# A change to a kernel

A Trainium2 kernel in Tile for eight cores. Each change is traced through the code before it is run; then its result is given, and at the end why.

## The inputs

From the reference program:

~~~python
kernel_name = 'mk_adaln_d1_jaxref_r8_bed3bb'
_drawn_inputs = setup_float32
def setup_float32(seed: int=0):
    np.random.seed(seed)
    _w = jnp.asarray
    def _L0_attn_setup():
        import math
        import jax, jax.numpy as jnp
        import numpy as np
        B, S, D, H = (2, 256, 128, 16)
        HD = D // H
        key = jax.random.key(0)
        k1, k2, k3 = jax.random.split(key, 3)
        h = jax.random.normal(k1, (B, S, D), dtype=jnp.float32)
        Wqvk = jax.random.normal(k2, (D, 3 * D), dtype=jnp.float32) * (1.0 / math.sqrt(D))
        Wo = jax.random.normal(k3, (D, D), dtype=jnp.float32) * (1.0 / math.sqrt(D))
        return {'h': h, 'Wqvk': Wqvk, 'Wo': Wo}
    _L0_attn_in = _L0_attn_setup()
    def _L0_ffn_setup():
        import jax, jax.numpy as jnp
        import numpy as np
        B, S, D = (2, 256, 128)
        E, H, K = (8, 704, 2)
        N_RESERVED = 4
        key = jax.random.key(0)
        ks = jax.random.split(key, 5)
        scale = 0.02
        x = jax.random.normal(ks[0], (B, S, D), dtype=jnp.float32)
        gate_w = jax.random.normal(ks[1], (E, D), dtype=jnp.float32) * scale
        w1 = jax.random.normal(ks[2], (E, D, H), dtype=jnp.float32) * scale
        w3 = jax.random.normal(ks[3], (E, D, H), dtype=jnp.float32) * scale
        w2 = jax.random.normal(ks[4], (E, H, D), dtype=jnp.float32) * scale
        return {'x': x, 'gate_w': gate_w, 'w1': w1, 'w2': w2, 'w3': w3}
    _L0_ffn_in = _L0_ffn_setup()
    _L0_c = _w((lambda *s: np.random.randn(*s).astype(np.float32) * 0.05)(8, 128))
    _L0_wmod = _w((lambda *s: np.random.randn(*s).astype(np.float32) * 0.05)(128, 6 * 128) * 128 ** (-0.5))
    _d = {'L0_attn_h': _L0_attn_in['h'], 'L0_attn_Wqvk': _L0_attn_in['Wqvk'], 'L0_attn_Wo': _L0_attn_in['Wo'], 'L0_ffn_gate_w': _L0_ffn_in['gate_w'], 'L0_ffn_w1': _L0_ffn_in['w1'], 'L0_ffn_w2': _L0_ffn_in['w2'], 'L0_ffn_w3': _L0_ffn_in['w3'], 'L0_c': _L0_c, 'L0_wmod': _L0_wmod}
    _x0 = _d['L0_attn_h']
    _d['L0_attn_h'] = jax.random.normal(jax.random.fold_in(jax.random.key(0), 1), (8, 256, 128), dtype=_x0.dtype)
    del _x0
    return _d
def setup_float32(seed=0):
    import zlib
    import numpy as np
    out = dict(_drawn_inputs(seed))
    spreads = {}
    factors = {'L0_ffn_gate_w': 8.0, 'L0_ffn_w1': 8.0, 'L0_ffn_w2': 8.0, 'L0_ffn_w3': 8.0}
    for name, (base, spread) in spreads.items():
        noise = np.random.default_rng([zlib.crc32(name.encode()), seed]).standard_normal(out[name].shape)
        drawn = base * np.exp(spread * noise) if base else spread * noise
        out[name] = jnp.asarray(drawn.astype(out[name].dtype))
    for name, factor in factors.items():
        out[name] = (out[name] * factor).astype(out[name].dtype)
    return out
def setup_inputs():
    return {k: jnp.asarray(v).astype(jnp.bfloat16) for k, v in setup_float32(0).items()}
~~~

## The kernel

This version passes the check below.

~~~python
import numpy as np
from concourse import mybir, bass
CORES = ("core_a", "core_b", "hbm")
BF = mybir.dt.bfloat16
F32 = mybir.dt.float32
ALU = mybir.AluOpType
ACTF = mybir.ActivationFunctionType
X = mybir.AxisListType.X
E, H, NCH = 4, 704, 22
SCALE = 128.0 ** -0.5
def input_shard_spec():
    return {"L0_attn_h": (CORES, None, None), "L0_c": (CORES, None)}
def bc(ap, axis, n):
    ap = ap.unsqueeze(axis)
    shape = list(ap.shape)
    shape[axis] = n
    return ap.to_broadcast(shape)
def kernel(tc, ins, outs):
    nc = tc.nc
    out = outs[0]
    x, Wqvk, Wo = ins["L0_attn_h"], ins["L0_attn_Wqvk"], ins["L0_attn_Wo"]
    gw, w1, w2, w3 = ins["L0_ffn_gate_w"], ins["L0_ffn_w1"], ins["L0_ffn_w2"], ins["L0_ffn_w3"]
    c, wmod = ins["L0_c"], ins["L0_wmod"]
    V, S, G, T = nc.vector, nc.scalar, nc.gpsimd, nc.tensor
    import ml_dtypes
    idn = nc.inline_tensor(np.eye(128).astype(ml_dtypes.bfloat16), name="idn")
    hm_np = np.zeros((128, 4), np.float32)
    for p in range(128):
        hm_np[p, (p // 8) % 4] = 1.0
    idf = nc.inline_tensor(np.concatenate([hm_np, np.eye(128, dtype=np.float32)], 1), name="idf")
    with tc.sbuf_pool(name="sb", bufs=1) as sb, tc.psum_pool(name="ps", bufs=1) as ps:
        def t_(shape, dt=BF, name=None):
            return sb.tile(shape, dt, name=name)
        _n = [0]
        def tmp(shape, dt=F32):
            _n[0] += 1
            return sb.tile(shape, dt, name=f"tmp{_n[0]}")
        def p_(tag, shape, dt=F32):
            _n[0] += 1
            return ps.tile(shape, dt, name=f"ps{_n[0]}", tag=tag, bufs={"s": 3, "o": 1, "m": 1}[tag])
        xs = t_([128, 2, 128], BF, "xs")
        ccol = t_([128, 1], BF, "ccol")
        wm = t_([128, 768], BF, "wm")
        wq = t_([128, 384], BF, "wq")
        wo = t_([128, 128], BF, "wo")
        gws = t_([4, 128], BF, "gws")
        idb = t_([128, 128], BF, "idb")
        ihf = t_([128, 132], F32, "ihf")
        w1s = t_([128, E, H], BF, "w1s")
        w3s = t_([128, E, H], BF, "w3s")
        w2s = t_([128, NCH, 128], BF, "w2s")
        every = [t_([128, 8, 128], BF, f"every{i}") for i in range(2)]
        nc.sync.dma_start(out=xs[:], in_=x[0].rearrange("(t p) d -> p t d", p=128))
        nc.scalar.dma_start(out=ccol[:], in_=c.rearrange("o d -> d o"))
        G.dma_start(out=idb[:], in_=idn[:, :])
        nc.sync.dma_start(out=wm[:], in_=wmod[:, :])
        nc.scalar.dma_start(out=wq[:], in_=Wqvk[:, :])
        G.dma_start(out=ihf[:], in_=idf[:, :])
        nc.sync.dma_start(out=wo[:], in_=Wo[:, :])
        G.dma_start(out=gws[:], in_=gw[0:4, :])
        nc.sync.dma_start(out=w1s[:], in_=w1[0:4].rearrange("e d h -> d e h"))
        nc.sync.dma_start(out=w3s[:], in_=w3[0:4].rearrange("e d h -> d e h"))
        nc.sync.dma_start(out=w2s[:], in_=w2[0:4].rearrange("e h d -> (e h) d").rearrange("(c p) d -> p c d", p=128))
        hm = ihf[:, 0:4]
        idfp = ihf[:, 4:132]
        half = tmp([128, 1])
        G.memset(half[:], -0.5)
        vaug = t_([128, 2, 16, 9], BF, "vaug")
        G.memset(vaug[:, :, :, 8:9], 1.0)
        def layernorm_stats(src):
            st, mv, rs = tmp([128, 6]), tmp([128, 2]), tmp([128, 1])
            V.bn_stats(st[:], src)
            V.bn_aggr(mv[:], st[:])
            V.tensor_scalar(mv[:, 1:2], mv[:, 1:2], 1e-5, None, ALU.add)
            G.tensor_tensor(rs[:], mv[:, 1:2], half[:], ALU.pow)
            return mv, rs
        cf, th, sc = tmp([128, 1]), tmp([128, 1]), tmp([128, 1])
        S.activation(th[:], ccol[:], ACTF.Tanh, scale=0.5)
        V.tensor_scalar(cf[:], ccol[:], 0.5, None, ALU.mult)
        V.scalar_tensor_tensor(sc[:], th[:], 1.0, cf[:], ALU.add, ALU.mult)
        s3 = t_([128, 3], BF, "s3")
        r1, r2 = tmp([128, 1]), tmp([128, 1])
        V.tensor_copy(s3[:, 0:1], sc[:])
        V.tensor_tensor(r1[:], sc[:], s3[:, 0:1], ALU.subtract)
        V.tensor_copy(s3[:, 1:2], r1[:])
        V.tensor_tensor(r2[:], r1[:], s3[:, 1:2], ALU.subtract)
        V.tensor_copy(s3[:, 2:3], r2[:])
        mcol_p = p_("m", [128, 4])
        for k, j in enumerate((1, 0, 4, 3)):
            T.matmul(mcol_p[:, k:k + 1], lhsT=wm[:, j * 128:(j + 1) * 128], rhs=s3[:, 0:1], start=True, stop=True)
        mcol = tmp([128, 4])
        V.tensor_copy(mcol[:], mcol_p[:])
        V.tensor_scalar(mcol.rearrange("p (k two) -> p k two", two=2)[:, :, 0:1],
                        mcol.rearrange("p (k two) -> p k two", two=2)[:, :, 0:1], 1.0, None, ALU.add)
        gB_p = p_("o", [128, 2, 128])
        for k in range(3):
            T.matmul(gB_p[:], lhsT=s3[:, k:k + 1].to_broadcast([128, 128]),
                     rhs=wm[:].rearrange("p (a b d) -> p a b d", a=2, b=3)[:, :, 2, :],
                     start=(k == 0), stop=(k == 2))
        sg, ab = tmp([128, 2, 128]), tmp([128, 2, 128])
        gB = tmp([128, 2, 128])
        V.tensor_scalar(sg[:], gB_p[:], 0.0, 0.5, ALU.is_ge, ALU.subtract)
        S.activation(ab[:], gB_p[:], ACTF.Abs, scale=2.0)
        V.scalar_tensor_tensor(gB[:], ab[:], 0.5, sg[:], ALU.max, ALU.mult)
        wog = t_([128, 128], BF, "wog")
        V.tensor_tensor(wog[:], wo[:], gB[:, 0, :], ALU.mult)
        w2g = t_([128, NCH, 128], BF, "w2g")
        xn = t_([128, 2, 128], BF, "xn")
        hT = t_([128, 2, 128], BF, "hT")
        hT_p = p_("m", [128, 2, 128], BF)
        for i in range(2):
            mv, rs = layernorm_stats(xs[:, i, :])
            V.tensor_scalar(xn[:, i, :], xs[:, i, :], mv[:, 0:1], rs[:], ALU.subtract, ALU.mult)
            T.transpose(hT_p[:, i, :], xn[:, i, :], idb[:])
        V.tensor_scalar(hT[:], hT_p[:], mcol[:, 0:1], mcol[:, 1:2], ALU.mult, ALU.add)
        hTf = hT[:].rearrange("p i s -> p (i s)")
        qk_p = p_("s", [128, 2, 512])
        q_p, k_p = qk_p[:, 0, 0:256], qk_p[:, 1, 0:256]
        T.matmul(q_p, lhsT=wq[:, 0:128], rhs=hTf, start=True, stop=True)
        T.matmul(k_p, lhsT=wq[:, 256:384], rhs=hTf, start=True, stop=True)
        v_p = p_("o", [128, 2, 128])
        for i in range(2):
            T.matmul(v_p[:, i, :], lhsT=hT[:, i, :], rhs=wq[:, 128:256], start=True, stop=True)
        qm = t_([128, 2, 4, 128], BF, "qm")
        kT = t_([128, 2, 128], BF, "kT")
        q_v = q_p.rearrange("p (i s) -> p i s", i=2)
        S.copy(kT[:].rearrange("p i s -> p (i s)"), k_p)
        for j in range(4):
            if j < 2:
                V.tensor_scalar(qm[:, :, j, :], q_v, hm[:, j:j + 1], None, ALU.mult)
            else:
                S.activation(qm[:, :, j, :], q_v, ACTF.Copy, scale=hm[:, j:j + 1])
        V.tensor_copy(vaug[:, :, :, 0:8], v_p[:].rearrange("p i (h e) -> p i h e", e=8))
        gwT_p = p_("m", [128, 4], BF)
        T.transpose(gwT_p[:], gws[:], idb[0:4, 0:4])
        gwT = tmp([128, 4])
        V.tensor_copy(gwT[:], gwT_p[:])
        P = {}
        def scores(i, tt, gp):
            s_p = p_("s", [128, 2, 512])
            for gg in range(2):
                g = 2 * gp + gg
                T.matmul(s_p[:, gg, :], lhsT=kT[32 * g:32 * g + 32, tt, :],
                         rhs=qm[32 * g:32 * g + 32, i].rearrange("p j s -> p (j s)"), start=True, stop=True)
            pt = t_([128, 8, 128], BF, f"P{i}{tt}{gp}")
            S.activation(pt[:].rearrange("p h s -> p (h s)"), s_p[:].rearrange("p a b -> p (a b)"), ACTF.Exp, scale=SCALE)
            if i == tt:
                for gg in range(2):
                    G.affine_select(pt[:, 4 * gg:4 * gg + 4, :], pt[:, 4 * gg:4 * gg + 4, :], [[0, 4], [1, 128]],
                                    ALU.is_ge, 0.0, base=0, channel_multiplier=-1)
            P[(i, tt, gp)] = pt
        def attend(i):
            o_p = p_("o", [128, 16, 9])
            on = t_([128, 16, 8], BF, f"on{i}")
            rd = tmp([128, 16])
            for gp in range(2):
                for tt in ([0] if i == 0 else [1, 0]):
                    scores(i, tt, gp)
                for k in range(8):
                    h = 8 * gp + k
                    tts = [0] if i == 0 else [1, 0]
                    for n, tt in enumerate(tts):
                        T.matmul(o_p[:, h, :], lhsT=P[(i, tt, gp)][:, k, :], rhs=vaug[:, tt, h, :],
                                 start=(n == 0), stop=(n == len(tts) - 1))
            V.reciprocal(rd[:], o_p[:, :, 8])
            V.tensor_tensor(on[:], o_p[:, :, 0:8], bc(rd[:], 2, 8), ALU.mult)
            return on
        x2, h2, cws = [], [], []
        def mid(i, on):
            oT_p = p_("m", [128, 128], BF)
            T.transpose(oT_p[:], on[:].rearrange("p h e -> p (h e)"), idb[:])
            oT = t_([128, 128], BF, f"oT{i}")
            V.tensor_copy(oT[:], oT_p[:])
            wo_p = p_("m", [128, 128])
            T.matmul(wo_p[:], lhsT=oT[:], rhs=wog[:], start=True, stop=True)
            x2i = tmp([128, 128])
            V.tensor_tensor(x2i[:], wo_p[:], xs[:, i, :], ALU.add)
            mv, rs = layernorm_stats(x2i[:])
            xn2 = tmp([128, 128])
            V.tensor_scalar(xn2[:], x2i[:], mv[:, 0:1], rs[:], ALU.subtract, ALU.mult)
            hp = p_("m", [128, 128])
            T.transpose(hp[:], xn2[:], idfp)
            h2i = t_([128, 128], BF, f"h2{i}")
            V.tensor_scalar(h2i[:], hp[:], mcol[:, 2:3], mcol[:, 3:4], ALU.mult, ALU.add)
            h2f = tmp([128, 128])
            S.activation(h2f[:], hp[:], ACTF.Identity, scale=mcol[:, 2:3], bias=mcol[:, 3:4])
            x2.append(x2i)
            h2.append(h2i)
            lg_p = p_("m", [128, 4])
            T.matmul(lg_p[:], lhsT=h2f[:], rhs=gwT[:], start=True, stop=True)
            lg = tmp([128, 8])
            V.memset(lg[:, 4:8], -3.0e38)
            V.tensor_copy(lg[:, 0:4], lg_p[:])
            m8 = tmp([128, 8])
            V.max(m8[:], lg[:])
            hs = tmp([128, 1])
            V.tensor_tensor(hs[:], m8[:, 0:1], m8[:, 1:2], ALU.add)
            dl = tmp([128, 4])
            V.scalar_tensor_tensor(dl[:], lg[:, 0:4], 2.0, hs[:].to_broadcast([128, 4]), ALU.mult, ALU.subtract)
            tt_ = tmp([128, 4])
            S.activation(tt_[:], dl[:], ACTF.Tanh, scale=0.5)
            mk = tmp([128, 4])
            V.tensor_scalar(mk[:], lg[:, 0:4], m8[:, 1:2], 0.5, ALU.is_ge, ALU.mult)
            cw = tmp([128, 4])
            V.scalar_tensor_tensor(cw[:], tt_[:], 1.0, mk[:], ALU.add, ALU.mult)
            cws.append(cw)
        w1f = w1s[:].rearrange("p e h -> p (e h)")
        w3f = w3s[:].rearrange("p e h -> p (e h)")
        def ffn(i):
            y_p = p_("o", [128, E, 128])
            acc = x2[i]
            for q0 in range(0, NCH, 4):
                cs = list(range(q0, min(q0 + 4, NCH)))
                n = len(cs)
                ab_p = p_("s", [128, 2, 512])
                for k, ch in enumerate(cs):
                    T.matmul(ab_p[:, 0, k * 128:(k + 1) * 128], lhsT=w1f[:, ch * 128:(ch + 1) * 128], rhs=h2[i][:], start=True, stop=True)
                for k, ch in enumerate(cs):
                    T.matmul(ab_p[:, 1, k * 128:(k + 1) * 128], lhsT=w3f[:, ch * 128:(ch + 1) * 128], rhs=h2[i][:], start=True, stop=True)
                sl = sb.tile([128, 512], BF, name=f"sl{i}{q0}", tag="sl", bufs=3)
                hh = sb.tile([128, 4, 128], BF, name=f"hh{i}{q0}", tag="hh", bufs=3)
                S.activation(sl[:, 0:n * 128], ab_p[:, 0, 0:n * 128], ACTF.Silu)
                V.tensor_tensor(hh[:].rearrange("p a b -> p (a b)")[:, 0:n * 128], sl[:, 0:n * 128], ab_p[:, 1, 0:n * 128], ALU.mult)
                for k, ch in enumerate(cs):
                    lo = ch * 128
                    while lo < ch * 128 + 128:
                        e = lo // H
                        hi = min(ch * 128 + 128, (e + 1) * H)
                        a, b = lo - ch * 128, hi - ch * 128
                        T.matmul(y_p[:, e, :], lhsT=hh[a:b, k, :], rhs=w2g[a:b, ch, :],
                                 start=(lo == e * H), stop=(hi == (e + 1) * H))
                        if hi == (e + 1) * H:
                            nacc = tmp([128, 128]) if e < 3 else t_([128, 128], BF, f"mine{i}")
                            V.scalar_tensor_tensor(nacc[:], y_p[:, e, :], cws[i][:, e:e + 1], acc[:], ALU.mult, ALU.add)
                            acc = nacc
                        lo = hi
            return acc
        on0 = attend(0)
        on1 = attend(1)
        G.tensor_tensor(w2g[:], w2s[:], bc(gB[:, 1, :], 1, NCH), ALU.mult)
        mid(0, on0)
        mid(1, on1)
        with tc.collective(replica_groups=[list(range(8))], shared_outs=[every[0][:], every[1][:]], sems=2) as cc:
            for i in range(2):
                mine = ffn(i)
                inc = cc.remote_dma_broadcast_einops(every[i][:], mine[:], remote_sem=cc.sems[i], repeat="R p f -> S p R f")
                cc.wait_inc(cc.sems[i], inc, acquire=[every[i][:]])
                nc.sync.dma_start(out=out[:, i * 128:(i + 1) * 128, :].rearrange("r p d -> p r d"), in_=every[i][:])
~~~

## The check

Each version is built for the chip and then run in the instruction-level simulator with its race detector on. The run must end, and the outputs must be finite and agree with the reference within bounds. A version can fail by a data race, a semaphore race, a deadlock, NaN or inf, wrong values, a read of memory that it has not written, or a refusal by the build. The simulator fills memory that was never written with NaN and refuses most reads of bytes that still belong to an earlier tile. Tile gives a tile its slot at its first write; tiles of one tag take their slots in the order in which the code first writes them, while other ready work may be reordered; a deadlock over slots is found when the kernel is built.

## Change 1, to the kernel above

~~~diff
--- before.py
+++ after.py
@@ -22,16 +22,10 @@
     gw, w1, w2, w3 = ins["L0_ffn_gate_w"], ins["L0_ffn_w1"], ins["L0_ffn_w2"], ins["L0_ffn_w3"]
     c, wmod = ins["L0_c"], ins["L0_wmod"]
     V, S, G, T = nc.vector, nc.scalar, nc.gpsimd, nc.tensor
-    import ml_dtypes
-    idn = nc.inline_tensor(np.eye(128).astype(ml_dtypes.bfloat16), name="idn")
-    hm_np = np.zeros((128, 4), np.float32)
-    for p in range(128):
-        hm_np[p, (p // 8) % 4] = 1.0
-    idf = nc.inline_tensor(np.concatenate([hm_np, np.eye(128, dtype=np.float32)], 1), name="idf")
     with tc.sbuf_pool(name="sb", bufs=1) as sb, tc.psum_pool(name="ps", bufs=1) as ps:
+        _n = [0]
         def t_(shape, dt=BF, name=None):
             return sb.tile(shape, dt, name=name)
-        _n = [0]
         def tmp(shape, dt=F32):
             _n[0] += 1
             return sb.tile(shape, dt, name=f"tmp{_n[0]}")
@@ -43,206 +37,311 @@
         wm = t_([128, 768], BF, "wm")
         wq = t_([128, 384], BF, "wq")
         wo = t_([128, 128], BF, "wo")
-        gws = t_([4, 128], BF, "gws")
-        idb = t_([128, 128], BF, "idb")
-        ihf = t_([128, 132], F32, "ihf")
+        gwb = t_([128, 4], BF, "gwb")
         w1s = t_([128, E, H], BF, "w1s")
         w3s = t_([128, E, H], BF, "w3s")
         w2s = t_([128, NCH, 128], BF, "w2s")
         every = [t_([128, 8, 128], BF, f"every{i}") for i in range(2)]
-        nc.sync.dma_start(out=xs[:], in_=x[0].rearrange("(t p) d -> p t d", p=128))
-        nc.scalar.dma_start(out=ccol[:], in_=c.rearrange("o d -> d o"))
-        G.dma_start(out=idb[:], in_=idn[:, :])
-        nc.sync.dma_start(out=wm[:], in_=wmod[:, :])
-        nc.scalar.dma_start(out=wq[:], in_=Wqvk[:, :])
-        G.dma_start(out=ihf[:], in_=idf[:, :])
-        nc.sync.dma_start(out=wo[:], in_=Wo[:, :])
-        G.dma_start(out=gws[:], in_=gw[0:4, :])
-        nc.sync.dma_start(out=w1s[:], in_=w1[0:4].rearrange("e d h -> d e h"))
-        nc.sync.dma_start(out=w3s[:], in_=w3[0:4].rearrange("e d h -> d e h"))
-        nc.sync.dma_start(out=w2s[:], in_=w2[0:4].rearrange("e h d -> (e h) d").rearrange("(c p) d -> p c d", p=128))
-        hm = ihf[:, 0:4]
-        idfp = ihf[:, 4:132]
+        idb = t_([128, 128], BF, "idb")
+        idf = tmp([128, 128])
+        msk = t_([128, 128], BF, "msk")
+        wqm = t_([128, 4, 128], BF, "wqm")
+        vaug = t_([128, 2, 16, 9], BF, "vaug")
         half = tmp([128, 1])
-        G.memset(half[:], -0.5)
-        vaug = t_([128, 2, 16, 9], BF, "vaug")
-        G.memset(vaug[:, :, :, 8:9], 1.0)
-        def layernorm_stats(src):
-            st, mv, rs = tmp([128, 6]), tmp([128, 2]), tmp([128, 1])
-            V.bn_stats(st[:], src)
-            V.bn_aggr(mv[:], st[:])
-            V.tensor_scalar(mv[:, 1:2], mv[:, 1:2], 1e-5, None, ALU.add)
-            G.tensor_tensor(rs[:], mv[:, 1:2], half[:], ALU.pow)
-            return mv, rs
-        cf, th, sc = tmp([128, 1]), tmp([128, 1]), tmp([128, 1])
-        S.activation(th[:], ccol[:], ACTF.Tanh, scale=0.5)
-        V.tensor_scalar(cf[:], ccol[:], 0.5, None, ALU.mult)
-        V.scalar_tensor_tensor(sc[:], th[:], 1.0, cf[:], ALU.add, ALU.mult)
-        s3 = t_([128, 3], BF, "s3")
-        r1, r2 = tmp([128, 1]), tmp([128, 1])
-        V.tensor_copy(s3[:, 0:1], sc[:])
-        V.tensor_tensor(r1[:], sc[:], s3[:, 0:1], ALU.subtract)
-        V.tensor_copy(s3[:, 1:2], r1[:])
-        V.tensor_tensor(r2[:], r1[:], s3[:, 1:2], ALU.subtract)
-        V.tensor_copy(s3[:, 2:3], r2[:])
-        mcol_p = p_("m", [128, 4])
-        for k, j in enumerate((1, 0, 4, 3)):
-            T.matmul(mcol_p[:, k:k + 1], lhsT=wm[:, j * 128:(j + 1) * 128], rhs=s3[:, 0:1], start=True, stop=True)
-        mcol = tmp([128, 4])
-        V.tensor_copy(mcol[:], mcol_p[:])
-        V.tensor_scalar(mcol.rearrange("p (k two) -> p k two", two=2)[:, :, 0:1],
-                        mcol.rearrange("p (k two) -> p k two", two=2)[:, :, 0:1], 1.0, None, ALU.add)
-        gB_p = p_("o", [128, 2, 128])
-        for k in range(3):
-            T.matmul(gB_p[:], lhsT=s3[:, k:k + 1].to_broadcast([128, 128]),
-                     rhs=wm[:].rearrange("p (a b d) -> p a b d", a=2, b=3)[:, :, 2, :],
-                     start=(k == 0), stop=(k == 2))
-        sg, ab = tmp([128, 2, 128]), tmp([128, 2, 128])
-        gB = tmp([128, 2, 128])
-        V.tensor_scalar(sg[:], gB_p[:], 0.0, 0.5, ALU.is_ge, ALU.subtract)
-        S.activation(ab[:], gB_p[:], ACTF.Abs, scale=2.0)
-        V.scalar_tensor_tensor(gB[:], ab[:], 0.5, sg[:], ALU.max, ALU.mult)
-        wog = t_([128, 128], BF, "wog")
-        V.tensor_tensor(wog[:], wo[:], gB[:, 0, :], ALU.mult)
         w2g = t_([128, NCH, 128], BF, "w2g")
-        xn = t_([128, 2, 128], BF, "xn")
-        hT = t_([128, 2, 128], BF, "hT")
-        hT_p = p_("m", [128, 2, 128], BF)
-        for i in range(2):
-            mv, rs = layernorm_stats(xs[:, i, :])
-            V.tensor_scalar(xn[:, i, :], xs[:, i, :], mv[:, 0:1], rs[:], ALU.subtract, ALU.mult)
-            T.transpose(hT_p[:, i, :], xn[:, i, :], idb[:])
-        V.tensor_scalar(hT[:], hT_p[:], mcol[:, 0:1], mcol[:, 1:2], ALU.mult, ALU.add)
-        hTf = hT[:].rearrange("p i s -> p (i s)")
-        qk_p = p_("s", [128, 2, 512])
-        q_p, k_p = qk_p[:, 0, 0:256], qk_p[:, 1, 0:256]
-        T.matmul(q_p, lhsT=wq[:, 0:128], rhs=hTf, start=True, stop=True)
-        T.matmul(k_p, lhsT=wq[:, 256:384], rhs=hTf, start=True, stop=True)
-        v_p = p_("o", [128, 2, 128])
-        for i in range(2):
-            T.matmul(v_p[:, i, :], lhsT=hT[:, i, :], rhs=wq[:, 128:256], start=True, stop=True)
-        qm = t_([128, 2, 4, 128], BF, "qm")
-        kT = t_([128, 2, 128], BF, "kT")
-        q_v = q_p.rearrange("p (i s) -> p i s", i=2)
-        S.copy(kT[:].rearrange("p i s -> p (i s)"), k_p)
-        for j in range(4):
-            if j < 2:
-                V.tensor_scalar(qm[:, :, j, :], q_v, hm[:, j:j + 1], None, ALU.mult)
-            else:
-                S.activation(qm[:, :, j, :], q_v, ACTF.Copy, scale=hm[:, j:j + 1])
-        V.tensor_copy(vaug[:, :, :, 0:8], v_p[:].rearrange("p i (h e) -> p i h e", e=8))
-        gwT_p = p_("m", [128, 4], BF)
-        T.transpose(gwT_p[:], gws[:], idb[0:4, 0:4])
-        gwT = tmp([128, 4])
-        V.tensor_copy(gwT[:], gwT_p[:])
-        P = {}
-        def scores(i, tt, gp):
-            s_p = p_("s", [128, 2, 512])
-            for gg in range(2):
-                g = 2 * gp + gg
-                T.matmul(s_p[:, gg, :], lhsT=kT[32 * g:32 * g + 32, tt, :],
-                         rhs=qm[32 * g:32 * g + 32, i].rearrange("p j s -> p (j s)"), start=True, stop=True)
-            pt = t_([128, 8, 128], BF, f"P{i}{tt}{gp}")
-            S.activation(pt[:].rearrange("p h s -> p (h s)"), s_p[:].rearrange("p a b -> p (a b)"), ACTF.Exp, scale=SCALE)
-            if i == tt:
+        w1f = w1s[:].rearrange("p e h -> p (e h)")
+        w3f = w3s[:].rearrange("p e h -> p (e h)")
+        ET = mybir.EngineType
+        with tc.manual_schedule(engines={ET.PE, ET.DVE, ET.Activation, ET.Pool, ET.SP}), \
+                tc.collective(replica_groups=[list(range(8))], shared_outs=[every[0][:], every[1][:]], sems=2) as cc:
+            nc.sync.dma_start(out=xs[:], in_=x[0].rearrange("(t p) d -> p t d", p=128))
+            nc.scalar.dma_start(out=ccol[:], in_=c.rearrange("o d -> d o"))
+            nc.sync.dma_start(out=wm[:], in_=wmod[:, :])
+            nc.sync.dma_start(out=wq[:], in_=Wqvk[:, :])
+            nc.sync.dma_start(out=w1s[:], in_=w1[0:4].rearrange("e d h -> d e h"))
+            nc.sync.dma_start(out=w3s[:], in_=w3[0:4].rearrange("e d h -> d e h"))
+            nc.sync.dma_start(out=wo[:], in_=Wo[:, :])
+            nc.sync.dma_start(out=gwb[:], in_=gw[0:4, :].rearrange("e d -> d e"))
+            w2v = w2[0:4].rearrange("e h d -> (e h) d").rearrange("(c p) d -> p c d", p=128)
+            nc.sync.dma_start(out=w2s[:, 0:11, :], in_=w2v[:, 0:11, :])
+            nc.sync.dma_start(out=w2s[:, 11:22, :], in_=w2v[:, 11:22, :])
+            V.memset(idb[:], 1.0)
+            V.memset(msk[:], 0.0)
+            V.memset(half[:], -0.5)
+            V.memset(wqm[:], 0.0)
+            V.memset(vaug[:, :, :, 8:9], 1.0)
+            G.affine_select(idb[:], idb[:], [[1, 128]], ALU.is_equal, 0.0, base=0, channel_multiplier=-1)
+            G.affine_select(msk[:], msk[:], [[1, 128]], ALU.is_ge, -1.0e5, base=0, channel_multiplier=-1)
+            G.tensor_copy(idf[:], idb[:])
+            def ln_stats(src):
+                st, mv, rs = tmp([128, 6]), tmp([128, 2]), tmp([128, 1])
+                V.bn_stats(st[:], src)
+                V.bn_aggr(mv[:], st[:])
+                V.tensor_scalar(mv[:, 1:2], mv[:, 1:2], 1e-5, None, ALU.add)
+                G.tensor_tensor(rs[:], mv[:, 1:2], half[:], ALU.pow)
+                return mv, rs
+            def premask(s_p):
                 for gg in range(2):
-                    G.affine_select(pt[:, 4 * gg:4 * gg + 4, :], pt[:, 4 * gg:4 * gg + 4, :], [[0, 4], [1, 128]],
-                                    ALU.is_ge, 0.0, base=0, channel_multiplier=-1)
-            P[(i, tt, gp)] = pt
-        def attend(i):
-            o_p = p_("o", [128, 16, 9])
-            on = t_([128, 16, 8], BF, f"on{i}")
-            rd = tmp([128, 16])
-            for gp in range(2):
-                for tt in ([0] if i == 0 else [1, 0]):
-                    scores(i, tt, gp)
+                    T.matmul(s_p[:, gg, :], lhsT=idb[:], rhs=bc(msk[:], 1, 4), start=True, stop=False)
+            sA, sB = p_("s", [128, 2, 512]), p_("s", [128, 2, 512])
+            premask(sA)
+            premask(sB)
+            ln1 = [None, None]
+            ln1[0] = ln_stats(xs[:, 0, :])
+            th, sc = tmp([128, 1]), tmp([128, 1])
+            S.activation(th[:], ccol[:], ACTF.Tanh, scale=0.5)
+            V.scalar_tensor_tensor(sc[:], th[:], 1.0, ccol[:], ALU.add, ALU.mult)
+            s3 = t_([128, 3], BF, "s3")
+            V.tensor_copy(s3[:, 0:1], sc[:])
+            ln1[1] = ln_stats(xs[:, 1, :])
+            mcol_p = p_("m", [128, 4])
+            for k, j in enumerate((1, 4, 0, 3)):
+                T.matmul(mcol_p[:, k:k + 1], lhsT=wm[:, j * 128:(j + 1) * 128], rhs=s3[:, 0:1], start=True, stop=True)
+            V.tensor_copy(wqm[:].rearrange("p j (g jj e) -> p j g jj e", g=4, jj=4)[:, 0, :, 0, :],
+                          wq[:, 0:128].rearrange("p (g jj e) -> p g jj e", g=4, jj=4)[:, :, 0, :])
+            for j in range(1, 4):
+                V.tensor_copy(wqm[:].rearrange("p j (g jj e) -> p j g jj e", g=4, jj=4)[:, j, :, j, :],
+                              wq[:, 0:128].rearrange("p (g jj e) -> p g jj e", g=4, jj=4)[:, :, j, :])
+            mcol = tmp([128, 4])
+            V.tensor_scalar(mcol[:, 0:2], mcol_p[:, 0:2], 0.5, 1.0, ALU.mult, ALU.add)
+            V.tensor_scalar(mcol[:, 2:4], mcol_p[:, 2:4], 0.5, None, ALU.mult)
+            CA, CB, SA, SB = (mcol[:, k:k + 1] for k in range(4))
+            hT, kT, qm = [], [], []
+            hps = []
+            for i in range(2):
+                xn = t_([128, 128], BF, f"xn{i}")
+                mv, rs = ln1[i]
+                V.tensor_scalar(xn[:], xs[:, i, :], mv[:, 0:1], rs[:], ALU.subtract, ALU.mult)
+                hp = p_("mo"[i], [128, 128], BF)
+                T.transpose(hp[:], xn[:], idb[:])
+                hps.append(hp)
+                hT.append(t_([128, 128], BF, f"hT{i}"))
+                qm.append(t_([128, 4, 128], BF, f"qm{i}"))
+                kT.append(t_([128, 128], BF, f"kT{i}"))
+            V.tensor_scalar(hT[0][:], hps[0][:], CA, SA, ALU.mult, ALU.add)
+            V.tensor_scalar(hT[1][:], hps[1][:], CA, SA, ALU.mult, ALU.add)
+            r1, r2 = tmp([128, 1]), tmp([128, 1])
+            qkv0 = p_("s", [128, 2, 512])
+            for j in range(2):
+                T.matmul(qkv0[:, 0, j * 128:(j + 1) * 128], lhsT=wqm[:, j, :], rhs=hT[0][:], start=True, stop=True)
+            T.matmul(qkv0[:, 1, 0:128], lhsT=wq[:, 256:384], rhs=hT[0][:], start=True, stop=True)
+            for j in range(2, 4):
+                T.matmul(qkv0[:, 0, j * 128:(j + 1) * 128], lhsT=wqm[:, j, :], rhs=hT[0][:], start=True, stop=True)
+            T.matmul(qkv0[:, 1, 128:256], lhsT=hT[0][:], rhs=wq[:, 128:256], start=True, stop=True)
+            V.tensor_copy(qm[0][:, 0:2, :].rearrange("p j s -> p (j s)"), qkv0[:, 0, 0:256])
+            S.copy(kT[0][:], qkv0[:, 1, 0:128])
+            S.copy(qm[0][:, 2:4, :].rearrange("p j s -> p (j s)"), qkv0[:, 0, 256:512])
+            V.tensor_copy(vaug[:, 0, :, 0:8], qkv0[:, 1, 128:256].rearrange("p (h e) -> p h e", e=8))
+            P = {}
+            def score_mm(s_p, i, tt, gp, masked):
+                for gg in range(2):
+                    g = 2 * gp + gg
+                    T.matmul(s_p[:, gg, :], lhsT=kT[tt][32 * g:32 * g + 32, :],
+                             rhs=qm[i][32 * g:32 * g + 32].rearrange("p j s -> p (j s)"), start=not masked, stop=True)
+            def expo(s_p, i, tt, gp):
+                pt = t_([128, 8, 128], BF, f"P{i}{tt}{gp}")
+                S.activation(pt[:].rearrange("p h s -> p (h s)"), s_p[:].rearrange("p a b -> p (a b)"), ACTF.Exp, scale=SCALE)
+                P[(i, tt, gp)] = pt
+            def av(o_p, i, gp):
+                tts = [0] if i == 0 else [1, 0]
                 for k in range(8):
                     h = 8 * gp + k
-                    tts = [0] if i == 0 else [1, 0]
                     for n, tt in enumerate(tts):
                         T.matmul(o_p[:, h, :], lhsT=P[(i, tt, gp)][:, k, :], rhs=vaug[:, tt, h, :],
                                  start=(n == 0), stop=(n == len(tts) - 1))
-            V.reciprocal(rd[:], o_p[:, :, 8])
-            V.tensor_tensor(on[:], o_p[:, :, 0:8], bc(rd[:], 2, 8), ALU.mult)
-            return on
-        x2, h2, cws = [], [], []
-        def mid(i, on):
-            oT_p = p_("m", [128, 128], BF)
-            T.transpose(oT_p[:], on[:].rearrange("p h e -> p (h e)"), idb[:])
-            oT = t_([128, 128], BF, f"oT{i}")
-            V.tensor_copy(oT[:], oT_p[:])
-            wo_p = p_("m", [128, 128])
-            T.matmul(wo_p[:], lhsT=oT[:], rhs=wog[:], start=True, stop=True)
-            x2i = tmp([128, 128])
-            V.tensor_tensor(x2i[:], wo_p[:], xs[:, i, :], ALU.add)
-            mv, rs = layernorm_stats(x2i[:])
-            xn2 = tmp([128, 128])
-            V.tensor_scalar(xn2[:], x2i[:], mv[:, 0:1], rs[:], ALU.subtract, ALU.mult)
-            hp = p_("m", [128, 128])
-            T.transpose(hp[:], xn2[:], idfp)
-            h2i = t_([128, 128], BF, f"h2{i}")
-            V.tensor_scalar(h2i[:], hp[:], mcol[:, 2:3], mcol[:, 3:4], ALU.mult, ALU.add)
-            h2f = tmp([128, 128])
-            S.activation(h2f[:], hp[:], ACTF.Identity, scale=mcol[:, 2:3], bias=mcol[:, 3:4])
-            x2.append(x2i)
-            h2.append(h2i)
-            lg_p = p_("m", [128, 4])
-            T.matmul(lg_p[:], lhsT=h2f[:], rhs=gwT[:], start=True, stop=True)
-            lg = tmp([128, 8])
-            V.memset(lg[:, 4:8], -3.0e38)
-            V.tensor_copy(lg[:, 0:4], lg_p[:])
-            m8 = tmp([128, 8])
-            V.max(m8[:], lg[:])
-            hs = tmp([128, 1])
-            V.tensor_tensor(hs[:], m8[:, 0:1], m8[:, 1:2], ALU.add)
-            dl = tmp([128, 4])
-            V.scalar_tensor_tensor(dl[:], lg[:, 0:4], 2.0, hs[:].to_broadcast([128, 4]), ALU.mult, ALU.subtract)
-            tt_ = tmp([128, 4])
-            S.activation(tt_[:], dl[:], ACTF.Tanh, scale=0.5)
-            mk = tmp([128, 4])
-            V.tensor_scalar(mk[:], lg[:, 0:4], m8[:, 1:2], 0.5, ALU.is_ge, ALU.mult)
-            cw = tmp([128, 4])
-            V.scalar_tensor_tensor(cw[:], tt_[:], 1.0, mk[:], ALU.add, ALU.mult)
-            cws.append(cw)
-        w1f = w1s[:].rearrange("p e h -> p (e h)")
-        w3f = w3s[:].rearrange("p e h -> p (e h)")
-        def ffn(i):
-            y_p = p_("o", [128, E, 128])
-            acc = x2[i]
-            for q0 in range(0, NCH, 4):
-                cs = list(range(q0, min(q0 + 4, NCH)))
-                n = len(cs)
+            def normalize(i, o_p):
+                on = t_([128, 16, 8], BF, f"on{i}")
+                rd = tmp([128, 16])
+                V.reciprocal(rd[:], o_p[:, :, 8])
+                V.tensor_tensor(on[:], o_p[:, :, 0:8], bc(rd[:], 2, 8), ALU.mult)
+                return on
+            score_mm(sA, 0, 0, 0, True)
+            expo(sA, 0, 0, 0)
+            score_mm(sB, 0, 0, 1, True)
+            expo(sB, 0, 0, 1)
+            kv1 = p_("m", [128, 2, 128])
+            q1 = p_("o", [128, 512])
+            T.matmul(kv1[:, 0, :], lhsT=wq[:, 256:384], rhs=hT[1][:], start=True, stop=True)
+            T.matmul(kv1[:, 1, :], lhsT=hT[1][:], rhs=wq[:, 128:256], start=True, stop=True)
+            for j in range(4):
+                T.matmul(q1[:, j * 128:(j + 1) * 128], lhsT=wqm[:, j, :], rhs=hT[1][:], start=True, stop=True)
+            V.tensor_copy(kT[1][:], kv1[:, 0, :])
+            V.tensor_copy(qm[1][:].rearrange("p j s -> p (j s)"), q1[:])
+            V.tensor_copy(vaug[:, 1, :, 0:8], kv1[:, 1, :].rearrange("p (h e) -> p h e", e=8))
+            V.tensor_tensor(r1[:], sc[:], s3[:, 0:1], ALU.subtract)
+            V.tensor_copy(s3[:, 1:2], r1[:])
+            V.tensor_tensor(r2[:], r1[:], s3[:, 1:2], ALU.subtract)
+            V.tensor_copy(s3[:, 2:3], r2[:])
+            gwT = tmp([128, 4])
+            G.tensor_copy(gwT[:], gwb[:])
+            sC = p_("s", [128, 2, 512])
+            premask(sC)
+            score_mm(sC, 1, 1, 0, True)
+            expo(sC, 1, 1, 0)
+            o0 = p_("o", [128, 16, 9])
+            av(o0, 0, 0)
+            sA2 = p_("s", [128, 2, 512])
+            score_mm(sA2, 1, 0, 0, False)
+            expo(sA2, 1, 0, 0)
+            gB_p = p_("m", [128, 2, 128])
+            for k in range(3):
+                T.matmul(gB_p[:], lhsT=s3[:, k:k + 1].to_broadcast([128, 128]),
+                         rhs=wm[:].rearrange("p (a b d) -> p a b d", a=2, b=3)[:, :, 2, :],
+                         start=(k == 0), stop=(k == 2))
+            sg, ab, gB = tmp([128, 2, 128]), tmp([128, 2, 128]), tmp([128, 2, 128])
+            V.tensor_scalar(sg[:], gB_p[:], 0.0, 0.5, ALU.is_ge, ALU.subtract)
+            V.scalar_tensor_tensor(ab[:], gB_p[:], 2.0, sg[:], ALU.mult, ALU.mult)
+            V.scalar_tensor_tensor(gB[:], ab[:], 0.5, sg[:], ALU.max, ALU.mult)
+            wog = t_([128, 128], BF, "wog")
+            V.tensor_tensor(wog[:], wo[:], gB[:, 0, :], ALU.mult)
+            av(o0, 0, 1)
+            on0 = normalize(0, o0)
+            x2, h2, h2f, cws = {}, {}, {}, {}
+            def mid_a(i, on):
+                oT_p = p_("m", [128, 128], BF)
+                T.transpose(oT_p[:], on[:].rearrange("p h e -> p (h e)"), idb[:])
+                oT = t_([128, 128], BF, f"oT{i}")
+                V.tensor_copy(oT[:], oT_p[:])
+                wo_p = p_("m", [128, 128])
+                T.matmul(wo_p[:], lhsT=oT[:], rhs=wog[:], start=True, stop=True)
+                x2i = tmp([128, 128])
+                V.tensor_tensor(x2i[:], wo_p[:], xs[:, i, :], ALU.add)
+                mv, rs = ln_stats(x2i[:])
+                xn2 = tmp([128, 128])
+                V.tensor_scalar(xn2[:], x2i[:], mv[:, 0:1], rs[:], ALU.subtract, ALU.mult)
+                x2[i] = x2i
+                return xn2
+            def mid_b(i, xn2):
+                hp = p_("m", [128, 128])
+                T.transpose(hp[:], xn2[:], idf[:])
+                h2i = t_([128, 128], BF, f"h2{i}")
+                V.tensor_scalar(h2i[:], hp[:], CB, SB, ALU.mult, ALU.add)
+                h2fi = tmp([128, 128])
+                V.tensor_scalar(h2fi[:], hp[:], CB, SB, ALU.mult, ALU.add)
+                h2[i], h2f[i] = h2i, h2fi
+            def gate(i):
+                lg_p = p_("m", [128, 4])
+                T.matmul(lg_p[:], lhsT=h2f[i][:], rhs=gwT[:], start=True, stop=True)
+                lg = tmp([128, 8])
+                V.memset(lg[:, 4:8], -3.0e38)
+                V.tensor_copy(lg[:, 0:4], lg_p[:])
+                m8 = tmp([128, 8])
+                V.max(m8[:], lg[:])
+                hs = tmp([128, 1])
+                V.tensor_tensor(hs[:], m8[:, 0:1], m8[:, 1:2], ALU.add)
+                dl = tmp([128, 4])
+                V.scalar_tensor_tensor(dl[:], lg[:, 0:4], 2.0, hs[:].to_broadcast([128, 4]), ALU.mult, ALU.subtract)
+                tt_ = tmp([128, 4])
+                S.activation(tt_[:], dl[:], ACTF.Tanh, scale=0.5)
+                mk = tmp([128, 4])
+                V.tensor_scalar(mk[:], lg[:, 0:4], m8[:, 1:2], 0.5, ALU.is_ge, ALU.mult)
+                cw = tmp([128, 4])
+                def fin():
+                    V.scalar_tensor_tensor(cw[:], tt_[:], 1.0, mk[:], ALU.add, ALU.mult)
+                cws[i] = cw
+                return fin
+            GR = [list(range(q0, min(q0 + 4, NCH))) for q0 in range(0, NCH, 4)]
+            abp, hhs = {}, {}
+            def ab_mm(i, q):
                 ab_p = p_("s", [128, 2, 512])
-                for k, ch in enumerate(cs):
-                    T.matmul(ab_p[:, 0, k * 128:(k + 1) * 128], lhsT=w1f[:, ch * 128:(ch + 1) * 128], rhs=h2[i][:], start=True, stop=True)
-                for k, ch in enumerate(cs):
-                    T.matmul(ab_p[:, 1, k * 128:(k + 1) * 128], lhsT=w3f[:, ch * 128:(ch + 1) * 128], rhs=h2[i][:], start=True, stop=True)
-                sl = sb.tile([128, 512], BF, name=f"sl{i}{q0}", tag="sl", bufs=3)
-                hh = sb.tile([128, 4, 128], BF, name=f"hh{i}{q0}", tag="hh", bufs=3)
+                for wsel, wf in enumerate((w1f, w3f)):
+                    for k, ch in enumerate(GR[q]):
+                        T.matmul(ab_p[:, wsel, k * 128:(k + 1) * 128], lhsT=wf[:, ch * 128:(ch + 1) * 128], rhs=h2[i][:],
+                                 start=True, stop=True)
+                abp[(i, q)] = ab_p
+            def glu(i, q):
+                n = len(GR[q])
+                ab_p = abp[(i, q)]
+                sl = sb.tile([128, 512], BF, name=f"sl{i}{q}", tag="sl", bufs=3)
+                hh = sb.tile([128, 4, 128], BF, name=f"hh{i}{q}", tag="hh", bufs=3)
                 S.activation(sl[:, 0:n * 128], ab_p[:, 0, 0:n * 128], ACTF.Silu)
                 V.tensor_tensor(hh[:].rearrange("p a b -> p (a b)")[:, 0:n * 128], sl[:, 0:n * 128], ab_p[:, 1, 0:n * 128], ALU.mult)
-                for k, ch in enumerate(cs):
+                hhs[(i, q)] = hh
+            acc, ypt = {}, {}
+            def y_mm(i, q):
+                if q == 0:
+                    ypt[i] = p_("om"[i], [128, E, 128])
+                    acc[i] = x2[i]
+                y_p = ypt[i]
+                done = []
+                for k, ch in enumerate(GR[q]):
                     lo = ch * 128
                     while lo < ch * 128 + 128:
                         e = lo // H
                         hi = min(ch * 128 + 128, (e + 1) * H)
                         a, b = lo - ch * 128, hi - ch * 128
-                        T.matmul(y_p[:, e, :], lhsT=hh[a:b, k, :], rhs=w2g[a:b, ch, :],
+                        T.matmul(y_p[:, e, :], lhsT=hhs[(i, q)][a:b, k, :], rhs=w2g[a:b, ch, :],
                                  start=(lo == e * H), stop=(hi == (e + 1) * H))
                         if hi == (e + 1) * H:
-                            nacc = tmp([128, 128]) if e < 3 else t_([128, 128], BF, f"mine{i}")
-                            V.scalar_tensor_tensor(nacc[:], y_p[:, e, :], cws[i][:, e:e + 1], acc[:], ALU.mult, ALU.add)
-                            acc = nacc
+                            done.append(e)
                         lo = hi
-            return acc
-        on0 = attend(0)
-        on1 = attend(1)
-        G.tensor_tensor(w2g[:], w2s[:], bc(gB[:, 1, :], 1, NCH), ALU.mult)
-        mid(0, on0)
-        mid(1, on1)
-        with tc.collective(replica_groups=[list(range(8))], shared_outs=[every[0][:], every[1][:]], sems=2) as cc:
-            for i in range(2):
-                mine = ffn(i)
-                inc = cc.remote_dma_broadcast_einops(every[i][:], mine[:], remote_sem=cc.sems[i], repeat="R p f -> S p R f")
+                return done
+            def combine(i, es):
+                for e in es:
+                    nacc = tmp([128, 128]) if e < 3 else t_([128, 128], BF, f"mine{i}")
+                    V.scalar_tensor_tensor(nacc[:], ypt[i][:, e, :], cws[i][:, e:e + 1], acc[i][:], ALU.mult, ALU.add)
+                    acc[i] = nacc
+            def send(i):
+                inc = cc.remote_dma_broadcast_einops(every[i][:], acc[i][:], remote_sem=cc.sems[i], repeat="R p f -> S p R f")
                 cc.wait_inc(cc.sems[i], inc, acquire=[every[i][:]])
                 nc.sync.dma_start(out=out[:, i * 128:(i + 1) * 128, :].rearrange("r p d -> p r d"), in_=every[i][:])
+            sB2 = p_("s", [128, 2, 512])
+            premask(sB2)
+            score_mm(sB2, 1, 1, 1, True)
+            expo(sB2, 1, 1, 1)
+            xn2_0 = mid_a(0, on0)
+            sC2 = p_("s", [128, 2, 512])
+            score_mm(sC2, 1, 0, 1, False)
+            expo(sC2, 1, 0, 1)
+            o1 = p_("o", [128, 16, 9])
+            av(o1, 1, 0)
+            mid_b(0, xn2_0)
+            for a in range(0, 22, 6):
+                b = min(a + 6, 22)
+                G.tensor_tensor(w2g[:, a:b, :], w2s[:, a:b, :], bc(gB[:, 1, :], 1, b - a), ALU.mult)
+            ab_mm(0, 0)
+            fin0 = gate(0)
+            ab_mm(0, 1)
+            av(o1, 1, 1)
+            glu(0, 0)
+            on1 = normalize(1, o1)
+            fin0()
+            ab_mm(0, 2)
+            pend = []
+            glu(0, 1)
+            xn2_1 = mid_a(1, on1)
+            d = y_mm(0, 0)
+            ab_mm(0, 3)
+            glu(0, 2)
+            d += y_mm(0, 1)
+            combine(0, d)
+            mid_b(1, xn2_1)
+            ab_mm(0, 4)
+            glu(0, 3)
+            d = y_mm(0, 2)
+            fin1 = gate(1)
+            combine(0, d)
+            ab_mm(0, 5)
+            glu(0, 4)
+            fin1()
+            d = y_mm(0, 3)
+            combine(0, d)
+            ab_mm(1, 0)
+            glu(0, 5)
+            d = y_mm(0, 4)
+            combine(0, d)
+            ab_mm(1, 1)
+            glu(1, 0)
+            d = y_mm(0, 5)
+            combine(0, d)
+            send(0)
+            ab_mm(1, 2)
+            glu(1, 1)
+            for q in range(6):
+                d = y_mm(1, q)
+                if q + 3 < 6:
+                    ab_mm(1, q + 3)
+                if q + 2 < 6:
+                    glu(1, q + 2)
+                combine(1, d)
+            send(1)
~~~

### Trace

1. Hunks in order.
   - Inline constants `idn`, `idf`, `hm_np` go; `_n` moves up.
   - `gws` becomes `gwb` [128,4]; `idb`, `idf`, `msk`, `wqm` are made on chip.
   - Everything from the loads on sits in `tc.manual_schedule(...)` plus `tc.collective(...)`.
   - Causal masking moves from `affine_select` on P to a matmul into PSUM.
   - Head masking moves from `qm` to `wqm`. `sc` is doubled. The `mcol` columns are permuted.
   - Attention, `mid_a`, `mid_b`, `gate` and the FFN pieces are interleaved by hand. Tags: s 3, o 1, m 1; sl and hh 3.
   - `send(0)` is placed among the FFN work of row block 1.

2. PSUM space. An s tile [128,2,512] F32 is 4 KiB per partition, two banks, so three slots take 6. The largest o and m tiles, [128,E,128] F32, are 2 KiB, one bank each. The total is 8, which is what PSUM has.

3. Constants. `V.memset(idb[:], 1.0)` and then `affine_select(... is_equal, 0.0, channel_multiplier=-1)` keeps 1 where s-p=0: an identity. `msk` starts at 0 and gets -1e5 where s-p<0. `idf` copies `idb` on Pool, all SBUF. `half`, `wqm` and the ones column of `vaug` are memset before use. No name of the removed constants (`hm`, `idfp`, `gws`) survives below.

4. `gwb` is loaded through `rearrange("e d -> d e")`: 128 partitions of 4 elements with DRAM step 128. Is that legal? The Trainium skill says that a strided last dim costs one descriptor per element: 512 descriptors, far below its per-engine limit. Source and destination have equal shapes and a plain dtype. Slow, yet in bounds.

5. Does the premask accumulate correctly? `T.matmul(s_p[:, gg, :], lhsT=idb[:], rhs=bc(msk[:], 1, 4), start=True, stop=False)` writes 512 columns in all four quadrants, one bank per gg. `score_mm(..., True)` has `start=not masked`, hence False, and closes with stop. The PSUM page says a start clears the bits of its own bank only. Between premask(sA) and score_mm(sA), starts hit sB, mcol_p (m), hp (m, o) and qkv0 (third s slot): other banks. The bits stay set and the scores add. The Out AP is [128,512] and rhs [128,4,128]; both hold 512 columns. Whether the builder also wants equal rank is not in the printed lines.

6. Orientation: out[p,j,s] is msk[p,s] with p the key and s the query; s>=p survives. exp((-1e5+score)·0.088) is exp(about -8800), hence 0, finite. Diagonals (0,0) and (1,1) are masked: sA, sB, sC, sB2. (1,0) uses sA2 and sC2 with False, so start=True. All six score tiles agree.

7. Row tiles: premask uses K=128 and scores K=32 at 32g, in one bank. The skill's collision concerns different row tiles of one tiling mode. Here each bank takes one full-height matmul and one row tile. The TensorE page adds that MATMULs start and complete in program order. In `y_mm`, chunk 5 splits at 64 into rows 0:64 for e=0 and 64:128 for e=1, both in the bank of `y_p`. That pair is of the warned kind, but it is the same instruction pair as in the version that passes this check, issued in the same order; the change adds no exposure.

8. s slots. First writes: sA, sB, qkv0, sC, sA2, sB2, sC2, ab(0,0), ... With written order kept on each engine, a first write must not need a reader written later. sC comes after both `expo` calls and the four qkv0 copies. sA2 follows, then sB2, sC2, each with its predecessor's `expo` earlier. ab(0,0) and ab(0,1) precede glu(0,0), two live of three. ab(0,2) follows glu(0,0); ab(0,3) follows glu(0,1); ab(1,2) follows glu(1,0). In the last loop, q=0 writes ab(1,3) after glu(1,1), with only (1,2) live; q=2 writes ab(1,5) after glu(1,3). Every wait points backwards.

9. m slot: mcol_p (read by both `tensor_scalar` before hp0), hp0 (read for hT[0]), kv1 (read for kT[1] and vaug), gB_p (read by sg and ab), then oT_p, wo_p, hp, lg_p for block 0, the same for block 1, then ypt[1]. lg_p of block 1 is copied inside `gate(1)`, long before `y_mm(1, 0)`.
   o slot: hp1, q1, o0, o1, ypt[0]. `normalize(0, o0)` precedes `av(o1, 1, 0)`, and `normalize(1, o1)` precedes `y_mm(0, 0)`. No cycle.

10. hh and sl slots: hh(0,3) is written after y_mm(0,0); hh(1,0) after y_mm(0,4); hh(1,1) after y_mm(0,5). In the loop, glu(1,2) follows y_mm(1,0), then glu(1,5) at q=3 follows y_mm(1,3). At most three live.

11. Bank sharing in qkv0: V reads bank 0 (cols 0:256), S reads bank 1, S reads bank 0, V reads bank 1. Could V and S meet? Same-bank accesses by two engines inside a tensor are serialised in trace order: V1 before S2, S1 before V2. That crossing is not circular. `combine` on DVE reads `ypt` between y_mm groups, serialised in the same way.

12. Values. `sc` is (tanh(c/2)+1)·c, twice silu. `mcol` multiplies by 0.5 and adds 1 for columns 0:2, chunks 1 and 4, the scales; columns 2:4 are chunks 0 and 3, the shifts. CA, SA feed hT; CB, SB feed `mid_b`. gB_p is 2g, ab = 2g·2·(±0.5) = |2g|, and gB = max(|2g|,0.5)·(±0.5), as before. `s3[:, 1:3]` is filled before the gB_p matmuls.

13. `wqm[:, j]` keeps columns g·32+j·8+e, the set that the old mask kept for (p//8)%4==j. qm shapes and the 32g slices match.

14. FFN ends: e=0 closes at chunk 5 (q=1), e=1 at 10 (q=2), e=2 at 16 (q=4), e=3 at 21 (q=5). `combine` gets [0],[1],[],[2],[3]. `fin0()` and `fin1()` write cw before the first combine of their block. On e=3, `acc[i]` is the bf16 `mine` tile that `send` broadcasts. `w2g` is written in slices 0:6, 6:12, 12:18, 18:22 before `y_mm(0, 0)`.

15. Collective: sems[0] and sems[1] each get one broadcast and one wait. `send(0)` needs no peer's wait first, so all cores can reach it; block 1's broadcast then waits at most on sems[0]. How `manual_schedule` and `collective` nest, and on which engine the wait sits, is in unseen code.

16. Weighing: no slot wait points forwards, the written bits hold, and the arithmetic matches. The riskiest new access is the score accumulation over a premasked bank, closed by `stop=True`, with starts elsewhere confined to other banks. What remains is builder acceptance of the broadcast rhs, the strided load and the nesting. The forecast is a pass.

Verdict before the run: it passes the check (chance of passing: 66 in 100).

### Result

The version failed with a data race.

~~~text
concourse.bass_interp.WorkerRaceCondition: Worker process crashed during simulation: 1 (exit code 1), 2 (exit code 1), 3 (exit code 1), 4 (exit code 1), 5 (exit code 1), 6 (exit code 1), 7 (exit code 1), 8 (exit code 1)
Worker 1 raised bass_rust.PsumBankConflict: PSUM bank conflict (core 0): PE WRITE(ps62_425) and the earlier PE WRITE(ps62_425) both use PSUM bank 7, partitions 0-31, and nothing orders them: the earlier instruction is PE instruction #264 and engine PE is only synchronized with PE instructions through #234. PSUM collision: two Tensor Engine matmuls from different row tiles (stationary operands at SBUF partitions 0 and 64, tiling mode 64x128) write the same PSUM bank quadrant (partitions 0-127 and 0-127) without ordering. The PE array runs different row tiles of one tiling mode concurrently; on  [cut]
Prior Instruction I-444 :  PE Matmult out=[dt.float32@ps62_425_set:[[512, 128], [1, 128]]] in=[dt.bfloat16@w2g_117_set+640:[[2816, 64], [1, 128]], dt.bfloat16@hh01_405_set+128:[[512, 64], [1, 128]]] start_tensor_calc=False stop_tensor_calc=True tile_size=(64, 128) tile_position=(0, 0) ldweights=False  layer=timed_kernel
Current Instruction I-445 :  PE Matmult out=[dt.float32@ps62_425_set+128:[[512, 128], [1, 128]]] in=[dt.bfloat16@w2g_117_set+180864:[[2816, 64], [1, 128]], dt.bfloat16@hh01_405_set+32896:[[512, 64], [1, 128]]] start_tensor_calc=True stop_tensor_calc=False tile_size=(64, 128) tile_position=(64, 0) ldweights=False  layer=timed_kernel
Prior Instruction Traceback:
File "kernel.py", line 316, in kernel
d += y_mm(0, 1)
File "kernel.py", line 273, in y_mm
T.matmul(y_p[:, e, :], lhsT=hhs[(i, q)][a:b, k, :], rhs=w2g[a:b, ch, :],
~~~

## Trying a fix

I-444 and I-445 both write `ps62_425`, which is `y_p`, in bank 7. Offset 640 is 5·128, so both are chunk 5: hh rows 0:64 close e=0, and rows 64:128 (180864 = 64·2816+640) start e=1. These are two row tiles of mode 64x128; the message is cut after that. Step 7 saw the pair but missed what ordered it. Before the change, the DVE read of `y_p[:, e, :]` stood between them, and Tile makes the second matmul wait for it in the shared bank. The change put that read in `combine`, after the whole group, which leaves queue order only. Chunk 16 repeats the split, e=2 to e=3, in both row blocks. A repair can restore the read at each close; `y_mm` covers all four pairs in one line.

~~~diff
--- before.py
+++ after.py
@@ -274,5 +274,5 @@
                                  start=(lo == e * H), stop=(hi == (e + 1) * H))
                         if hi == (e + 1) * H:
-                            done.append(e)
+                            combine(i, [e])
                         lo = hi
                 return done
~~~

The combine now reads the closed columns before the next row tile is issued, so each split pair is ordered through DVE. `done` stays empty, so the later `combine` calls do nothing and no expert is added twice. `fin0` and `fin1` precede their first closes, and every DVE operation ahead of a combine needs only earlier work, so no cycle arises. PSUM slots are unchanged. The collective's tail, unreached in the first run, is the remaining risk. Chance of passing: 86 in 100.

The patched version passed the check.

The pass confirms that a DVE read at each close orders the split pairs in the check; the version was not run on a chip. It cures the fault. It gives up running the reads after the whole group, behind `gate(1)` or `glu(1, q + 2)`, and at the unsplit e=1 close chunk 11 now waits too, more order than row tiles need. The later `combine` calls, now empty, could go.

## Why change 1 failed

The rule is in the message and on the Trainium skill's PSUM page: two row tiles of one tiling mode may not write one bank and quadrant at the same time, and software has to order them. Within one tile, Tile adds nothing between two TensorE writes beyond queue order. In the passing kernel the read of `y_p[:, e, :]` inside the loop gave that order, by a detour over DVE.

That page measured error 1004 for row tiles of one tiling mode at four or more columns; here there are 128. On trn2 the pair can raise that same error.

The trace in hindsight. Step 7 reached the right lines, even naming the pair as "of the warned kind", then closed it with "the same instruction pair as in the version that passes this check, issued in the same order; the change adds no exposure". That assumed that the order came from PE alone. Walking chunk 5 by hand in both versions, with the instructions of all engines, would have shown the missing read.

The statement cited in step 7, that MATMULs start and complete in program order, could not close it either: the same skill has row tiles running concurrently, and its PSUM page leaves their ordering to software.

Step 11 noted that DVE reads in `combine` are serialised between y_mm groups, without asking what that leaves inside one group. Step 7 also named only chunk 5, though step 14 lists a close at chunk 16, which splits at 64 too. Step 16 then called the score accumulation the riskiest new access and left this pair out of what remained.

To carry over. When a change moves a Vector or Scalar read of a PSUM bank out from between two matmuls, check whether that read was what ordered them: if they are different row tiles of one tiling mode (stationary operands on partitions 0:64 and 64:128 here) and they write one bank and quadrant, program order on TensorE is not enough.
